# A change to a kernel

A Trainium2 kernel in raw Bass. Each change is traced through the code before it is run; then its result is given, and at the end why.

## The inputs

The reference program's inputs, by name, type and shape:

~~~text
L0_attn_query: float32 [1, 2048, 128]
L0_attn_gain: float32 []
L0_attn_w_q: float32 [128, 128]
L0_attn_w_k: float32 [128, 128]
L0_attn_w_v: float32 [128, 128]
L0_attn_w_o: float32 [128, 128]
L0_ffn_W_r: float32 [128, 128]
L0_ffn_W_k: float32 [128, 128]
L0_ffn_W_v: float32 [128, 128]
L0_ffn_mu_r: float32 [128]
L0_ffn_mu_k: float32 [128]
L1_attn_W1: float32 [128, 128]
L1_attn_b1: float32 [128]
L1_attn_W2: float32 [128, 16]
L1_attn_b2: float32 [16]
L1_attn_W3: float32 [128, 16]
L1_attn_b3: float32 [16]
L1_attn_Wl1: float32 [128, 128]
L1_attn_bl1: float32 [128]
L1_attn_Wl2: float32 [128, 128]
L1_attn_bl2: float32 [128]
L1_attn_Wf1: float32 [256, 128]
L1_attn_bf1: float32 [128]
L1_attn_Wf2: float32 [128, 128]
L1_attn_bf2: float32 [128]
L1_attn_state_init: float32 [1, 128, 16]
L1_attn_A: float32 [128, 16]
L1_ffn_w1_w: float32 [512, 128]
L1_ffn_w1_s: float32 [512]
L1_ffn_w2_w: float32 [512, 128]
L1_ffn_w2_s: float32 [512]
L1_ffn_h1_w: float32 [512, 512]
L1_ffn_h1_s: float32 [512]
L1_ffn_h2_w: float32 [512, 512]
L1_ffn_h2_s: float32 [512]
L1_ffn_w3_w: float32 [128, 512]
L1_ffn_w3_s: float32 [128]
~~~

## The kernel

This version passes the check below. Parts that the changes do not touch are left out, as marked.

~~~python
from contextlib import ExitStack
import numpy as np
import concourse.bass as bass
from concourse import mybir
F32 = mybir.dt.float32
F32R = mybir.dt.float32r
ALU = mybir.AluOpType
ACT = mybir.ActivationFunctionType
AX = mybir.AxisListType
P = 128
CH = 512
HEADS = 16
HD = P // HEADS
NS = 16
GN = 2
NG = NS // GN
EPS_MP = 1e-4
EPS_LN = 1e-5
LN_EXP = "natural_log_exp_and_others"
MU_R, MU_K, BL1, BL2, BF1, BF2, B1, S3, S1, S2, SH1, SH2, B23 = 0, 1, 2, 3, 4, 5, 6, 7, 8, 12, 16, 20, 24
A_COL = 25
GAIN_COL = A_COL + NS
NSMALL = GAIN_COL + 1
def build(nc, t, out):
    x_d = t["x"]
    out_d = out.rearrange("a (n p) c -> (a p) n c", p=P)
    T = x_d.shape[1]
    NCH = T // CH
    NT = T // P
    TPC = CH // P
    HID = t["w_mlp"].shape[2]
    KH = HID // P
    res_gain = 1.0 + 0.5 / np.sqrt(0.5)
    out_gain = 0.5 / np.sqrt(0.5)
    ctx = ExitStack()
    with ctx:
        def sb(name, shape, dt=F32):
            return ctx.enter_context(nc.sbuf_tensor(name, shape, dt))
        def sem(name):
            return ctx.enter_context(nc.semaphore(name))
        ps = ctx.enter_context(nc.psum_tensor("ps", [P, 8, CH], F32))
        ident = sb("ident", [P, P])
        ones = sb("ones", [P, P])
        centre = sb("centre", [P, P])
        centre_r = sb("centre_r", [P, P], F32R)
        ones_n = sb("ones_n", [32, P])
        res_centre = sb("res_centre", [P, P])
        mask = sb("mask", [P, P])
        vec = sb("vec", [P, NSMALL])
        amat, gain = vec[:, A_COL:A_COL + NS], vec[:, GAIN_COL:GAIN_COL + 1]
        mu1 = sb("mu1", [P, 2])
        wa = sb("wa", [P, 4, P])
        wss = sb("wss", [P, 4])
        wnorm = sb("wnorm", [P, 4])
        wqk = sb("wqk", [P, 2, 2 * P], F32R)
        woT = sb("woT", [P, P])
        sm = sb("sm", [P, P])
        smax = sb("smax", [P, 1])
        ssum = sb("ssum", [P, 1])
# ... lines 60 to 68 left out
        w1 = sb("w1", [P, 7, 2, P], F32R)
# ... lines 70 to 77 left out
        NFILL = (nfill + 3) // 4
        LOW_SPANS = ((0, 4), (4, 8), (8, 11))
        NLOW = len(LOW_SPANS)
        DVE_LOWS = 8
# ... lines 82 to 90 left out
        def sb_and_f32(name, width):
            at = -(-nc.sbuf_base // 32) * 32
            rounded = sb(name, [P, 2, width], F32R)
            return rounded, nc.alloc_sbuf_tensor_at(name + "_f32", [P, 2, width], F32, offset=at)
        tr, t_f32 = sb_and_f32("tr", T)
        lr, l_f32 = sb_and_f32("lr", T)
        x1r, x1_f32 = sb_and_f32("x1r", T + 2)
        xr = sb("xr", [P, 2, T], F32R)
        bx1, bs1, bs2, bs3, bx2, bxt, bdl = [sb(n, [P, T]) for n in ("bx1", "bs1", "bs2", "bs3", "bx2", "bxt", "bdl")]
        q_sb = bx1[:, :].rearrange("p (n c) -> p n c", c=P)
        k_sb = bxt[:, :].rearrange("p (n c) -> p n c", c=P)
        sq = bdl[:, :].rearrange("p (n c) -> p n c", c=CH)
        w1raw = bdl[:, T // 2:T // 2 + 7 * P].rearrange("p (w c) -> p w c", c=P)
        FILL = T // HID
        slot = [xr[:, :, :].rearrange("p s (k n) -> p s k n", k=KH),
                x1r[:, :, 2:].rearrange("p s (k n) -> p s k n", k=KH),
                tr[:, :, :].rearrange("p s (k n) -> p s k n", k=KH)]
        vbuf = [b.rearrange("p (k n) -> p k n", k=GN)
                for b in (bx1[:, :], bx2[:, :], x1_f32[:, 0, 2:], x1_f32[:, 1, 2:], bs1[:, :],
                          bs2[:, :], bs3[:, :])]
        NB = len(vbuf)
        zmax = t_f32[:, 1, 0:2 * CH]
        products = l_f32[0:32, 0, :]
        magnitudes = l_f32[:, 1, :]
        D_BANK = (6, 7, 4, 5)
        delta_ps = ps[:, 6:8, :]
        hbuf = [b[:, :].rearrange("p (k n) -> p k n", k=KH) for b in (bs1, bs2)]
        low_max = sb("low_max", [P, NLOW])
        low_any = sb("low_any", [P, 1])
        ld_x = [sem(f"ld_x{c}") for c in range(NCH)]
        ld_f = [sem(f"ld_f{j}") for j in range(NFILL)]
        ld_wa, ld_vec, ld_w0, ld_w1, ld_h0, stored = [
            sem(n) for n in ("ld_wa", "ld_vec", "ld_w0", "ld_w1", "ld_h0", "stored")]
        pads, ident_ok, mask_ok, consts = [sem(n) for n in ("pads", "ident_ok", "mask_ok", "consts")]
        wnorm_ok, wo_step, ws_ok, wT_mm, wqk_hi, wqk_lo, woT_ok = [
            sem(n) for n in ("wnorm_ok", "wo_step", "ws_ok", "wT_mm", "wqk_hi",
# ... lines 127 to 131 left out
        fill_hi0, fill_hi, fill_lo, fill_lo_dve, state_mask = [
            sem(n) for n in ("fill_hi0", "fill_hi", "fill_lo", "fill_lo_dve", "state_mask")]
        x_hi, x_lo, qk_mm, sq_ok, k_ok, ss_ok, nrm_ok, nrm_step, qn_ok = [
            sem(n) for n in ("x_hi", "x_lo", "qk_mm", "sq_ok", "k_ok", "ss_ok", "nrm_ok", "nrm_step", "qn_ok")]
        sc_mm, sm_ok, smax_ok, exp_ok, srec_ok, prob_ok, u_mm, u_ok, m_mm, mix_ok = [
            sem(n) for n in ("sc_mm", "sm_ok", "smax_ok", "exp_ok", "srec_ok", "prob_ok", "u_mm", "u_ok", "m_mm",
                             "mix_ok")]
        y1_mm, y1_sq, y1_var, y1_ln, y1_rs, x1_ok, x1_hi = [
            sem(n) for n in ("y1_mm", "y1_sq", "y1_var", "y1_ln", "y1_rs", "x1_ok", "x1_hi")]
        rk_mm, th_ok, relu_ok, k2_ok, k2_hi, v_mm, p_ok, y2_ok, y2_mm, y2_sq, y2_var, y2_ln, y2_rs = [
            sem(n) for n in ("rk_mm", "th_ok", "relu_ok", "k2_ok", "k2_hi", "v_mm", "p_ok", "y2_ok", "y2_mm", "y2_sq",
                             "y2_var", "y2_ln", "y2_rs")]
        x2_ok, x2_hi, l1_mm, l1_ok, l1_hi, l2_mm, l2_ok, l2_hi = [
            sem(n) for n in ("x2_ok", "x2_hi", "l1_mm", "l1_ok", "l1_hi", "l2_mm", "l2_ok", "l2_hi")]
        f1_mm, f1_ok, f1_hi, xt_mm, xt_ok, xt_hi, d_mm, d_min, d_exp, d_ln, d_ok, d_ps = [
            sem(n) for n in ("f1_mm", "f1_ok", "f1_hi", "xt_mm", "xt_ok", "xt_hi", "d_mm", "d_min", "d_exp", "d_ln",
                             "d_ok", "d_ps")]
        c_mm, c_full, c_hi, c_lo, b_ok, bc_ok, bc_mm, w_ok, o2_ok = [
            sem(n) for n in ("c_mm", "c_full", "c_hi", "c_lo", "b_ok", "bc_ok", "bc_mm", "w_ok", "o2_ok")]
        e_t, e_v, e_zp, e_vp, e_da, e_ch, e_half, e_p, e_add, e_add_last, e_sum = [
            sem(n) for n in ("e_t", "e_v_dve", "e_z_pool", "e_v_pool", "e_da", "e_ch", "e_half", "e_p", "e_add",
                             "e_add_last", "e_sum")]
        y3_sq, y3_cp, y3_var, y3_ln, y3_rs, x3_ok, x3_hi = [
            sem(n) for n in ("y3_sq", "y3_copy", "y3_var", "y3_ln", "y3_rs", "x3_ok", "x3_hi")]
        low_ok, low_mm, low_flag = [sem(n) for n in ("low_ok", "low_mm", "low_flag")]
        x1_lo, k2_lo, x2_lo, l1_lo, l2_lo, f1_lo, xt_lo, x3_lo = [
            sem(n) for n in ("x1_lo", "k2_lo", "x2_lo", "l1_lo", "l2_lo", "f1_lo", "xt_lo", "x3_lo")]
        mlp_mm, m_act, m_full, m_hi, m_lo_p, m_lo_v = [
# ... lines 160 to 162 left out
        def cs(c):
            return slice(c * CH, (c + 1) * CH)
        def full(b):
            return b.bitcast(F32)
        def mm3(dst, w, xs, start=True, stop=True):
            nc.tensor.matmul(dst, w[0], xs[0], start=start, stop=False)
            nc.tensor.matmul(dst, w[0], xs[1], start=False, stop=False)
            return nc.tensor.matmul(dst, w[1], xs[0], start=False, stop=stop)
        def pair(w, *i):
            return w[(slice(None), *i, 0)], w[(slice(None), *i, 1)]
        def parts(b, c, shift=0):
            s = slice(c * CH + shift, (c + 1) * CH + shift)
            return b[:, 0, s], b[:, 1, s]
        def wait_split(eng, lo_sem, c):
            eng.wait_ge(lo_sem, c + 1)
        def v_on_pool(e, j):
            return e % 4 != 0 and 2 < e < NE - 1 and j == 1
        def v_by_dve(last):
            return sum(not v_on_pool(e, j) for e in range(last + 1) for j in range(GN))
        SOFTPLUS_TOP = 30.0
        def group_states(e):
            return [(e % NG) * GN + j for j in range(GN)]
        def pair_tokens(e):
            i = e // NG
            return slice(2 * i * CH, 2 * (i + 1) * CH)
        NE = NG * NCH // 2
        POOL_ADDS = tuple(e for e in range(NE - 1) if e % 2 == 0 or e > NG)
        def adds_up_to(e):
            return sum(a <= e for a in POOL_ADDS)
        NORM_GROUPS = ((0, NCH), (NCH, NCH + 2), (NCH + 2, 2 * NCH))
        def fill_span(j):
            return j * FILL, min((j + 1) * FILL, nfill)
        PAIR = 6 * KH
        RING_BANKS = (6, 7, 0, 1, 2, 3)
        RING = len(RING_BANKS)
        OUT_BANK = 4
        VAR_BANK = (0, 1, 4, 5)
        FLAG_BANK = 7
        def ring(b):
            return ps[:, RING_BANKS[b % RING], :]
        def mtile(i, stage, k, o):
            return PAIR * i + (2 * stage + k) * KH + o
        def mbank(i, stage, k, o):
            if stage == 0:
                return (PAIR + 2 * KH) * i + 2 * (k * KH + o)
            return (PAIR + 2 * KH) * i + 4 * KH + (2 * (stage - 1) + k) * KH + o
        def low_on_dve(n):
            return n % PAIR >= 2 * KH and n % 2 == 1
        def wait_low(eng, n):
            on_dve = sum(low_on_dve(j) for j in range(n + 1))
            eng.wait_ge(m_lo_p, n + 1 - on_dve)
            if on_dve:
                eng.wait_ge(m_lo_v, on_dve)
        def wait_bank(pe, b):
            if b >= RING:
                i, r = divmod(b - RING, PAIR + 2 * KH)
                if r >= 4 * KH:
                    pe.wait_ge(m_act, PAIR * i + r - 2 * KH + 1)
                elif r % 2:
                    pe.wait_ge(m_full, 2 * KH * i + r // 2 + 1)
                else:
                    pe.wait_ge(m_act, PAIR * i + r // 2 + 1)
        block = ctx.enter_context(nc.Block())
        @block.sync
        def _(sp):
            sp.dma_start(wa[:, :, :], t["w_attn"]).then_inc(ld_wa, 16)
            sp.dma_start(vec[:, :], t["small"]).then_inc(ld_vec, 16)
            for c in range(NCH):
                sp.dma_start(bx2[:, cs(c)], x_d[:, cs(c)]).then_inc(ld_x[c], 16)
            sp.dma_start(h0T[:, :], t["state"]).then_inc(ld_h0, 16)
            for j in range(NFILL):
                f0, f1 = fill_span(j)
                if j == 1:
                    sp.dma_start(w0raw[:, :, :], t["w_ffn"]).then_inc(ld_w0, 16)
                    sp.dma_start(w1raw, t["w_ssm"]).then_inc(ld_w1, 16)
                sp.dma_start(wf_raw[:, f0:f1, :], t["w_mlp"][:, f0:f1, :]).then_inc(ld_f[j], 16)
            with sp.Fori(0, NCH) as c:
                sp.wait_ge(o_ok, c * TPC + TPC + 1)
                sp.dma_start(out_d[:, bass.ts(c, TPC), :],
                             bdl[:, bass.ts(c, CH)].rearrange("p (n c) -> p n c", c=P)).then_inc(stored, 16)
            sp.wait_ge(stored, 16 * NCH)
        @block.gpsimd
        def _(pool):
            g = nc.gpsimd
            g.memset(ident[:, :], 0.0).then_inc(pads, 1)
            g.memset(mask[:, :], 0.0).then_inc(pads, 1)
            pool.wait_ge(pads, 2)
            g.affine_select(out=ident[:, :], in_=ident[:, :], compare_op=ALU.not_equal, fill=1.0, base=0,
                            pattern=[[-1, P]], channel_multiplier=1).then_inc(ident_ok, 1)
            m3 = mask[:, :].rearrange("p (h k) -> p h k", k=HD)
            g.affine_select(out=m3, in_=m3, compare_op=ALU.is_ge, fill=-1e30, base=0,
                            pattern=[[-HD, HEADS], [0, HD]], channel_multiplier=1).then_inc(mask_ok, 1)
            pool.wait_ge(mask_ok, 1)
            g.affine_select(out=m3, in_=m3, compare_op=ALU.is_ge, fill=-1e30, base=HD - 1,
                            pattern=[[HD, HEADS], [0, HD]], channel_multiplier=-1).then_inc(mask_ok, 1)
            pool.wait_ge(mask_ok, 2)
            g.memset(one_state[:, :], 0.0).then_inc(state_mask, 1)
            for j in range(3):
                pool.wait_ge(state_mask, j + 1)
                g.affine_select(out=one_state[:, :], in_=one_state[:, :], compare_op=ALU.not_equal, fill=1.0,
                                base=-32 * j, pattern=[[-1, NS]], channel_multiplier=1).then_inc(state_mask, 1)
            pool.wait_ge(ld_h0, 16)
            pool.wait_ge(state_mask, 4)
            g.tensor_copy(h0hi[:, :], h0T[:, :]).then_inc(h0f_ok, 1)
            pool.wait_ge(h0f_ok, 1)
            g.tensor_copy(h0T[0:64, :], full(h0hi[0:64, :])).then_inc(h0f_ok, 1)
            pool.wait_ge(h0f_ok, 2)
            g.tensor_tensor(h0T[64:96, :], h0T[64:96, :], full(h0hi[64:96, :]), ALU.subtract).then_inc(h0f_ok, 1)
            pool.wait_ge(h0f_ok, 3)
            def fill_low(f):
                g.tensor_tensor(wf[:, f, 1, :], wf_raw[:, f, :], full(wf[:, f, 0, :]), ALU.subtract).then_inc(fill_lo, 1)
            def late_fill_low(f):
                pool.wait_ge(fill_hi, f - 2 * FILL + 2)
                fill_low(f)
            f0, f1 = fill_span(0)
            pool.wait_ge(ld_f[0], 16)
            for f in range(f0, f1):
                g.tensor_copy(wf[:, f, 0, :], wf_raw[:, f, :]).then_inc(fill_hi0, 1)
            pool.wait_ge(fill_hi0, FILL)
            def c_parts(c):
                pool.wait_ge(c_full, c + 1)
                g.tensor_copy(tr[0:96, 0, cs(c)], bs3[0:96, cs(c)]).then_inc(c_hi, 1)
                pool.wait_ge(c_hi, c + 1)
                g.tensor_tensor(tr[32:64, 0, cs(c)], bs3[32:64, cs(c)], full(tr[32:64, 0, cs(c)]),
                                ALU.subtract).then_inc(c_lo, 1)
                pool.wait_ge(c_lo, c + 1)
            def direct(c):
                pool.wait_ge(d_ok, c + 1)
                pool.wait_ge(w_ok, c + 1)
                g.tensor_tensor(bxt[:, cs(c)], bxt[:, cs(c)], bdl[:, cs(c)], ALU.mult).then_inc(o2_ok, 1)
            c_parts(0)
            c_parts(1)
            direct(0)
            direct(1)
            pool.wait_ge(o2_ok, 2)
            c_parts(2)
            c_parts(3)
            direct(2)
            direct(3)
            pool.wait_ge(a_ok, 2)
            pool.wait_ge(xt_mm, NCH)
            on_pool = [(e, j, n) for e in range(NE) for j, n in enumerate(group_states(e)) if v_on_pool(e, j)]
            def z_product(r):
                e, j, n = on_pool[r]
                if r:
                    pool.wait_ge(e_vp, r)
                g.tensor_scalar(zmax, bdl[:, pair_tokens(e)], amax[:, n:n + 1], 0.0, ALU.mult,
                                ALU.add).then_inc(e_zp, 1)
# ... lines 311 to 313 left out
            for e in range(NE):
                if r < len(on_pool) and on_pool[r][0] == e + 2:
                    h, j, n = on_pool[r]
                    pool.wait_ge(e_zp, r + 1)
                    pool.wait_ge(e_t, GN * h + j + 1)
                    g.tensor_tensor(vbuf[h % NB][:, j, :], vbuf[h % NB][:, j, :], zmax, ALU.add).then_inc(e_vp, 1)
                    r += 1
                    if r < len(on_pool):
                        z_product(r)
                if e in POOL_ADDS:
                    pool.wait_ge(e_p, e + 1)
                    b = vbuf[e % NB]
                    g.tensor_tensor(b[:, 0, :], b[:, 0, :], b[:, 1, :], ALU.add).then_inc(e_add, 1)
# ... lines 327 to 340 left out
        def _(act):
# ... lines 342 to 352 left out
            def head_sd(h):
                g0, g1 = NORM_GROUPS[h]
                act.wait_ge(ss_ok, g1)
                a.activation(ss[:, g0:g1], ss[:, g0:g1], ACT.Sqrt, scale=1.0 / HD).then_inc(nrm_ok, 1)
# ... lines 357 to 366 left out
            def state_weights(n0, n1):
                for n in range(n0, n1):
                    a.activation(h0sel[:, n, :], h0T[:, :], ACT.Copy, scale=one_state[:, n:n + 1]).then_inc(h0sel_ok, 1)
# ... lines 370 to 381 left out
            act.wait_ge(ld_w1, 16)
            a.activation(w1[:, :, 0, :], w1raw[:, :, :], ACT.Copy).then_inc(w1_hi, 1)
            state_weights(9, 12)
            act.wait_ge(smax_ok, 1)
            a.activation(prob[:, :], sm[:, :], ACT.Exp, bias=smax[:, :], accum_out=ssum[:, :]).then_inc(exp_ok, 1)
            state_weights(12, 15)
            act.wait_ge(u_mm, 1)
            a.activation(u_sb[:, :], ps[:, 1, 0:P], ACT.Copy).then_inc(u_ok, 1)
            state_weights(15, NS)
            def fill_high(f0, f1):
                act.wait_ge(ld_f[f0 // FILL], 16)
                a.activation(wf[:, f0:f1, 0, :], wf_raw[:, f0:f1, :], ACT.Copy).then_inc(fill_hi, 1)
            fill_high(*fill_span(1))
            def rstds(var_sem, ln_sem, rs_sem, buf, bank, chunks=range(NCH)):
                for c in chunks:
                    act.wait_ge(var_sem, c + 1)
                    a.activation(buf[:, cs(c)], ps[:, bank + c, :], ACT.Ln, bias=eps_ln[:, :]).then_inc(ln_sem, 1)
                    act.wait_ge(ln_sem, c + 1)
                    a.activation(buf[:, cs(c)], buf[:, cs(c)], ACT.Exp, scale=-0.5).then_inc(rs_sem, 1)
            def square_and_norm(mm_sem, sq_sem, var_sem, ln_sem, rs_sem):
                def square(c):
                    act.wait_ge(mm_sem, c + 1)
                    a.activation(bs1[:, cs(c)], ps[:, 4 + c, :], ACT.Square).then_inc(sq_sem, 1)
                square(0)
                for c in range(NCH):
                    if c + 1 < NCH:
                        square(c + 1)
                    rstds(var_sem, ln_sem, rs_sem, bs2, 0, [c])
            square_and_norm(y1_mm, y1_sq, y1_var, y1_ln, y1_rs)
            for c in range(NCH):
                act.wait_ge(rk_mm, c + 1)
                act.wait_ge(y1_var, c + 1)
                a.activation(bs1[:, cs(c)], ps[:, c, :], ACT.Tanh, scale=0.5).then_inc(th_ok, 1)
                a.activation(bs2[:, cs(c)], ps[:, 4 + c, :], ACT.Relu).then_inc(relu_ok, 1)
                act.wait_ge(relu_ok, c + 1)
                a.activation(bs3[:, cs(c)], bs2[:, cs(c)], ACT.Square).then_inc(k2_ok, 1)
                if c < nfill - 2 * FILL:
                    fill_high(2 * FILL + c, 2 * FILL + c + 1)
            act.preload_act_table_set(LN_EXP)
            square_and_norm(y2_mm, y2_sq, y2_var, y2_ln, y2_rs)
            act.preload_act_table(ACT.Tanh)
            for c in range(NCH):
                act.wait_ge(l1_mm, c + 1)
                a.activation(bs1[:, cs(c)], ps[:, 4 + c, :], ACT.Relu, bias=vec[:, BL1:BL1 + 1]).then_inc(l1_ok, 1)
            for c in range(NCH):
                act.wait_ge(l2_mm, c + 1)
                a.activation(bs3[:, cs(c)], ps[:, c, :], ACT.Tanh, bias=vec[:, BL2:BL2 + 1]).then_inc(l2_ok, 1)
            act.preload_act_table_set(LN_EXP)
            for c in range(NCH):
                act.wait_ge(f1_mm, c + 1)
                a.activation(bs1[:, cs(c)], ps[:, 4 + c, :], ACT.Relu, bias=vec[:, BF1:BF1 + 1]).then_inc(f1_ok, 1)
            for c in range(NCH):
                act.wait_ge(xt_mm, c + 1)
                a.activation(bxt[:, cs(c)], ps[:, c, :], ACT.Identity, bias=vec[:, BF2:BF2 + 1]).then_inc(xt_ok, 1)
            def log_part(c, count=1):
                s = slice(c * CH, (c + count) * CH)
                act.wait_ge(d_min, c + count)
                a.activation(bs1[:, s], bs1[:, s], ACT.Exp).then_inc(d_exp, count)
                act.wait_ge(d_exp, c + count)
                a.activation(bs1[:, s], bs1[:, s], ACT.Ln, bias=1.0).then_inc(d_ln, count)
            def c_and_b(c, count=1):
                act.wait_ge(c_mm, c + count)
                s = slice(c * CH, (c + count) * CH)
                a.activation(products[:, s].rearrange("p (k n) -> p k n", n=CH), ps[96:128, c:c + count, :],
                             ACT.Identity, bias=vec[96:128, B23:B23 + 1]).then_inc(b_ok, count)
                a.activation(bs3[0:96, s].rearrange("p (k n) -> p k n", n=CH), ps[0:96, c:c + count, :],
                             ACT.Identity, bias=vec[0:96, B23:B23 + 1]).then_inc(c_full, count)
            def state_t(e):
                if e == 0:
                    act.wait_ge(d_ok, 2)
                if e == 4:
                    act.wait_ge(d_ok, NCH)
                if e == 6:
                    act.wait_ge(c_lo, NCH)
                if e >= NB:
                    act.wait_ge(e_sum, 2 * (e - NB + 1))
                for j, n in enumerate(group_states(e)):
                    a.activation(vbuf[e % NB][:, j, :], bdl[:, pair_tokens(e)], ACT.Exp,
                                 scale=amin[:, n:n + 1]).then_inc(e_t, 1)
            def state_da(e):
                on_pool = (e + 1) * GN - v_by_dve(e)
                act.wait_ge(e_v, v_by_dve(e))
                if on_pool:
                    act.wait_ge(e_vp, on_pool)
                a.activation(vbuf[e % NB][:, :, :], vbuf[e % NB][:, :, :], ACT.Exp, scale=-1.0, bias=1.0).then_inc(e_da, 1)
            def low_magnitude(j):
                f0, f1 = LOW_SPANS[j]
                act.wait_ge(fill_lo_dve, min(f1, DVE_LOWS))
                if f1 > DVE_LOWS:
                    act.wait_ge(fill_lo, f1 - DVE_LOWS)
                if j:
                    act.wait_ge(low_ok, j)
                a.activation(magnitudes[:, 0:(f1 - f0) * HID].rearrange("p (f c) -> p f c", c=HID),
                             full(wf[:, f0:f1, 1, :]), ACT.Abs, accum_out=low_max[:, j:j + 1]).then_inc(low_ok, 1)
            def y3_square(c):
                act.wait_ge(e_sum, 2 * NG * (c // 2 + 1) - 1 + c % 2)
                a.activation(bdl[:, cs(c)], ps[:, 4 + c % 2, :], ACT.Square).then_inc(y3_sq, 1)
            def y3_log(c):
                act.wait_ge(y3_var, c + 1)
                a.activation(bdl[:, cs(c)], ps[:, VAR_BANK[c], :], ACT.Ln, bias=eps_ln[:, :]).then_inc(y3_ln, 1)
            def y3_rstd(c):
                act.wait_ge(y3_ln, c + 1)
                a.activation(bdl[:, cs(c)], bdl[:, cs(c)], ACT.Exp, scale=-0.5).then_inc(y3_rs, 1)
# ... lines 485 to 513 left out
            def norm_sd(i, k):
                act.wait_ge(o_mv, 2 * i + k + 1)
                a.activation(rstd[:, k, :], mv[:, k, :, 1], ACT.Sqrt, scale=1.0 / P, bias=eps_ln[:, :]).then_inc(o_sd, 1)
            act.wait_ge(e_sum, 2 * (NE - 3))
            for i in range(NCH // 2):
                for stage, s in ((0, S1), (1, SH1), (2, SH2)):
# ... lines 520 to 523 left out
                    for k in range(2):
# ... lines 525 to 527 left out
                        for o in range(KH):
# ... lines 529 to 532 left out
                            a.activation(hbuf[k][:, o, :], ring(mbank(i, stage, k, o)),
                                         ACT.Gelu if stage else ACT.Silu,
                                         scale=vec[:, s + o:s + o + 1]).then_inc(m_act, 1)
                    if i > 0 and stage == 0:
                        norm_sd(i - 1, 0)
                        norm_sd(i - 1, 1)
            act.preload_act_table(ACT.Sqrt)
            norm_sd(NCH // 2 - 1, 0)
            norm_sd(NCH // 2 - 1, 1)
        @block.vector
        def _(dve):
            v = nc.vector
            v.memset(ones[:, :], 1.0 / P).then_inc(o_ok, 1)
            dve.wait_ge(o_ok, 1)
            v.memset(ones_n[:, :], 1.0).then_inc(consts, 1)
            v.memset(full(x1r[:, :, 0:2]), 0.0).then_inc(consts, 1)
            v.memset(eps_ln[:, :], EPS_LN).then_inc(consts, 1)
            dve.wait_ge(ident_ok, 1)
            v.tensor_scalar(centre[:, :], ident[:, :], 1.0 / P, None, ALU.subtract).then_inc(consts, 1)
            dve.wait_ge(consts, 4)
            v.tensor_copy(centre_r[:, :], centre[:, :]).then_inc(consts, 1)
            v.tensor_scalar(res_centre[:, :], centre[:, :], float(res_gain), None, ALU.mult).then_inc(consts, 1)
            def x_high(c):
                dve.wait_ge(ld_x[c], 16)
                v.tensor_copy(xr[:, 0, cs(c)], bx2[:, cs(c)]).then_inc(x_hi, 1)
            def x_low(c):
                dve.wait_ge(x_hi, c + 1)
                v.tensor_tensor(xr[:, 1, cs(c)], bx2[:, cs(c)], full(xr[:, 0, cs(c)]), ALU.subtract).then_inc(x_lo, 1)
            dve.wait_ge(wnorm_ok, 5)
            v.tensor_scalar(wnorm[:, :], wnorm[:, :], float(np.sqrt(P) * EPS_MP), None, ALU.add).then_inc(wnorm_ok, 1)
            dve.wait_ge(wnorm_ok, 6)
            v.reciprocal(wnorm[:, :], wnorm[:, :]).then_inc(wnorm_ok, 1)
            dve.wait_ge(wnorm_ok, 7)
            dve.wait_ge(ld_vec, 16)
            v.tensor_scalar(wnorm[:, :], wnorm[:, :], gain, None, ALU.mult).then_inc(wnorm_ok, 1)
            dve.wait_ge(wnorm_ok, 8)
            for i in range(4):
                v.tensor_scalar(wa[:, i, :], wa[:, i, :], wnorm[:, i:i + 1], None, ALU.mult).then_inc(ws_ok, 1)
            v.tensor_scalar(mu1[:, :], vec[:, MU_R:MU_R + 2], -1.0, 1.0, ALU.mult, ALU.add).then_inc(mu1_ok, 1)
            x_high(0)
            x_low(0)
            dve.wait_ge(wqk_hi, 1)
            v.tensor_tensor(wqk[:, 1, :], ps[:, 7, 0:2 * P], full(wqk[:, 0, :]), ALU.subtract).then_inc(wqk_lo, 1)
            for c in range(1, NCH):
                x_high(c)
                x_low(c)
            def centre_output_weights():
                dve.wait_ge(woT_ok, 1)
                v.tensor_reduce(mrow[:, :], woT[:, :], AX.X, ALU.add).then_inc(wo_step, 1)
                dve.wait_ge(wo_step, 1)
                v.tensor_scalar(mrow[:, :], mrow[:, :], 1.0 / P, None, ALU.mult).then_inc(wo_step, 1)
                dve.wait_ge(wo_step, 2)
                v.tensor_scalar(woT[:, :], woT[:, :], mrow[:, :], None, ALU.subtract).then_inc(wo_step, 1)
            def head_norms(h):
                s = slice(*NORM_GROUPS[h])
                dve.wait_ge(nrm_ok, h + 1)
                v.tensor_scalar(ss[:, s], ss[:, s], EPS_MP, None, ALU.add).then_inc(nrm_step, 1)
                dve.wait_ge(nrm_step, 3 * h + 1)
                v.tensor_tensor(qkrec[:, s], ss[:, s, :, 0, :], ss[:, s, :, 1, :], ALU.mult).then_inc(nrm_step, 1)
                dve.wait_ge(nrm_step, 3 * h + 2)
                v.reciprocal(qkrec[:, s], qkrec[:, s]).then_inc(nrm_step, 1)
            def normalise_q(h):
                s = slice(2 * h, 2 * h + 2)
                n = slice(4 * h, 4 * h + 4)
                dve.wait_ge(nrm_step, 3 * max(1, h))
                dve.wait_ge(k_ok, 2 * h + 2)
                qh = ps[:, s, :].rearrange("p b (t w c) -> p (b t) w c", t=2, w=2)[:, :, 0, :]
                r = qkrec[:, s].rearrange("p a b (h e) -> p (a b) h e", e=1).broadcast_to([P, 4, HEADS, HD])
                v.tensor_tensor(q_sb[:, n, :].rearrange("p n (h e) -> p n h e", e=HD),
                                qh.rearrange("p n (h e) -> p n h e", e=HD), r, ALU.mult).then_inc(qn_ok, 1)
            for p in range(2 * NCH):
                dve.wait_ge(sq_ok, p + 1)
# ... lines 605 to 617 left out
            def fill_low(f):
                if f < FILL:
                    dve.wait_ge(fill_hi0, f + 1)
                else:
                    dve.wait_ge(fill_hi, 1)
                v.tensor_tensor(wf[:, f, 1, :], wf_raw[:, f, :], full(wf[:, f, 0, :]),
                                ALU.subtract).then_inc(fill_lo_dve, 1)
# ... lines 625 to 630 left out
            dve.wait_ge(sm_ok, 1)
            v.tensor_reduce(smax[:, :], sm[:, :], AX.X, ALU.max, negate=True).then_inc(smax_ok, 1)
            dve.wait_ge(exp_ok, 1)
            v.reciprocal(srec[:, :], ssum[:, :]).then_inc(srec_ok, 1)
            dve.wait_ge(srec_ok, 1)
            v.tensor_scalar(prob[:, :], prob[:, :], srec[:, :], None, ALU.mult).then_inc(prob_ok, 1)
            dve.wait_ge(m_mm, 1)
            dve.wait_ge(consts, 6)
# ... lines 639 to 642 left out
            dve.wait_ge(mix_ok, 2)
            v.tensor_tensor(mixr[:, 1, :], mix[:, :], full(mixr[:, 0, :]), ALU.subtract).then_inc(mix_ok, 1)
            dve.wait_ge(w0_hi, 1)
            v.tensor_tensor(w0[:, :, 1, :], w0f[:, :, :], full(w0[:, :, 0, :]), ALU.subtract).then_inc(w0_lo, 1)
            dve.wait_ge(w1_hi, 1)
            v.tensor_tensor(w1[:, :, 1, :], w1raw[:, :, :], full(w1[:, :, 0, :]), ALU.subtract).then_inc(w1_lo, 1)
            v.tensor_scalar(amin[:, :], amat[:, :], 0.0, None, ALU.min).then_inc(a_ok, 1)
            v.tensor_scalar(amax[:, :], amat[:, :], 0.0, None, ALU.max).then_inc(a_ok, 1)
            for f in range(2, DVE_LOWS):
                fill_low(f)
            def split(full_sem, hi_sem, lo_sem, full_buf, dst, c):
                hi, lo = dst(c)
                dve.wait_ge(full_sem, c + 1)
                v.tensor_copy(hi, full_buf[:, cs(c)]).then_inc(hi_sem, 1)
                dve.wait_ge(hi_sem, c + 1)
                v.tensor_tensor(lo, full_buf[:, cs(c)], full(hi), ALU.subtract).then_inc(lo_sem, 1)
            for c in range(NCH):
                dve.wait_ge(y1_rs, c + 1)
                v.tensor_tensor(bx1[:, cs(c)], ps[:, 4 + c, :], bs2[:, cs(c)], ALU.mult).then_inc(x1_ok, 1)
                split(x1_ok, x1_hi, x1_lo, bx1, lambda c: parts(x1r, c, 2), c)
            def gate(c):
                dve.wait_ge(v_mm, c + 1)
                dve.wait_ge(th_ok, c + 1)
                v.scalar_tensor_tensor(bs1[:, cs(c)], bs1[:, cs(c)], 1.0, ps[:, c, :], ALU.add,
                                       ALU.mult).then_inc(p_ok, 1)
                dve.wait_ge(p_ok, c + 1)
                wait_split(dve, k2_lo, c)
                v.scalar_tensor_tensor(bs3[:, cs(c)], bs1[:, cs(c)], 0.5, bx1[:, cs(c)], ALU.mult,
                                       ALU.add).then_inc(y2_ok, 1)
            def split_k2(c):
                split(k2_ok, k2_hi, k2_lo, bs3, lambda c: parts(tr, c), c)
            split_k2(0)
            for c in range(1, NCH):
                split_k2(c)
                gate(c - 1)
            gate(NCH - 1)
            for c in range(NCH):
                dve.wait_ge(y2_rs, c + 1)
                v.tensor_tensor(bx2[:, cs(c)], ps[:, 4 + c, :], bs2[:, cs(c)], ALU.mult).then_inc(x2_ok, 1)
                split(x2_ok, x2_hi, x2_lo, bx2, lambda c: parts(xr, c), c)
            for c in range(NCH):
                split(l1_ok, l1_hi, l1_lo, bs1, lambda c: parts(tr, c), c)
            for c in range(NCH):
                split(l2_ok, l2_hi, l2_lo, bs3, lambda c: parts(lr, c), c)
            for c in range(NCH):
                split(f1_ok, f1_hi, f1_lo, bs1, lambda c: parts(tr, c), c)
            for c in range(NCH):
                split(xt_ok, xt_hi, xt_lo, bxt, lambda c: parts(x1r, c, 2), c)
            def bounded(c):
                dve.wait_ge(d_mm, c + 1)
                v.tensor_scalar(bs1[:, cs(c)], ps[:, D_BANK[c], :], vec[:, B1:B1 + 1], SOFTPLUS_TOP, ALU.add,
                                ALU.min).then_inc(d_min, 1)
            def step_size(c):
                dve.wait_ge(d_ln, c + 1)
                v.scalar_tensor_tensor(bdl[:, cs(c)], ps[:, D_BANK[c], :], vec[:, B1:B1 + 1], bs1[:, cs(c)],
                                       ALU.add, ALU.max).then_inc(d_ok, 1)
            def c_times_b(c):
                dve.wait_ge(b_ok, c + 1)
                dve.wait_ge(c_full, c + 1)
                v.scalar_tensor_tensor(products[:, cs(c)], ps[0:32, c, :], vec[0:32, B23:B23 + 1], products[:, cs(c)],
                                       ALU.add, ALU.mult).then_inc(bc_ok, 1)
            def weighted(c):
                dve.wait_ge(bc_mm, c + 1)
                v.tensor_tensor(bxt[:, cs(c)], bxt[:, cs(c)], ps[:, c, :], ALU.mult).then_inc(w_ok, 1)
            def state_v(e):
                for j, n in enumerate(group_states(e)):
                    if not v_on_pool(e, j):
                        dve.wait_ge(e_t, GN * e + j + 1)
                        tile = vbuf[e % NB][:, j, :].rearrange("p (k n) -> p k n", n=CH)
                        v.scalar_tensor_tensor(tile, delta_ps, amax[:, n:n + 1], tile, ALU.mult,
                                               ALU.add).then_inc(e_v, 1)
            def state_p_half(e, j):
                dve.wait_ge(e_da, e + 1)
                if j:
                    dve.wait_ge(e_half, 1)
                else:
                    dve.wait_ge(e_ch, e + 1)
                half = v.tensor_tensor(vbuf[e % NB][:, j, :].rearrange("p (k n) -> p k n", n=CH),
                                       vbuf[e % NB][:, j, :].rearrange("p (k n) -> p k n", n=CH),
                                       ps[:, 2 * j:2 * j + 2, :], ALU.mult)
                if not j:
                    half.then_inc(e_p, 1)
            def state_p(e):
                dve.wait_ge(e_da, e + 1)
                dve.wait_ge(e_ch, e + 1)
                v.tensor_tensor(vbuf[e % NB].rearrange("p j (k n) -> p (j k) n", n=CH),
                                vbuf[e % NB].rearrange("p j (k n) -> p (j k) n", n=CH), ps[:, 0:4, :],
                                ALU.mult).then_inc(e_p, 1)
            def y3_copy(c):
                dve.wait_ge(y3_sq, c + 1)
                v.tensor_copy(bxt[:, cs(c)], ps[:, 4 + c % 2, :]).then_inc(y3_cp, 1)
            def x3(c):
                dve.wait_ge(y3_rs, c + 1)
                v.tensor_tensor(bxt[:, cs(c)], bxt[:, cs(c)], bdl[:, cs(c)], ALU.mult).then_inc(x3_ok, 1)
                split(x3_ok, x3_hi, x3_lo, bxt, lambda c: parts(lr, c), c)
            bounded(0)
# ... lines 739 to 785 left out
                def gate_tile(o):
                    dve.wait_ge(m_act, mtile(i, stage, k, o) + 1)
                    v.scalar_tensor_tensor(hbuf[k][:, o, :], ring(mbank(i, stage, k, o) + 1),
                                           vec[:, S2 + o:S2 + o + 1], hbuf[k][:, o, :], ALU.mult,
                                           ALU.mult).then_inc(m_full, 1)
# ... lines 791 to 806 left out
            def residual(i, k):
                dve.wait_ge(o_mm, 2 * i + k + 1)
                v.scalar_tensor_tensor(bs3[:, k * CH:(k + 1) * CH], ps[:, OUT_BANK + k, :], vec[:, S3:S3 + 1],
                                       bxt[:, cs(2 * i + k)], ALU.mult, ALU.add).then_inc(o_y, 1)
# ... lines 811 to 827 left out
            def normalise(i, k):
                dve.wait_ge(o_sd, 2 * i + k + 1)
                v.reciprocal(rstd[:, k, :], rstd[:, k, :]).then_inc(o_rs, 1)
                dve.wait_ge(o_rs, 2 * i + k + 1)
                dve.wait_ge(o_stat, (2 * i + k) * 5 + 5)
                yt = ps[:, OUT_BANK + k, :].rearrange("p (n c) -> p n c", c=P)
                for n in range(TPC):
                    v.tensor_scalar(bdl[:, bass.ds((2 * i + k) * CH + n * P, P)], yt[:, n, :],
                                    mv[:, k, n, 0:1], rstd[:, k, n:n + 1], ALU.subtract,
                                    ALU.mult).then_inc(o_ok, 1)
# ... lines 838 to 861 left out
        def _(pe):
# ... lines 863 to 885 left out
            pe.wait_ge(wo_step, 3)
            m.matmul(ps[:, 1, 0:P], prob[:, :], woT[:, :], start=True, stop=True).then_inc(u_mm, 1)
            pe.wait_ge(u_ok, 1)
            pe.wait_ge(ws_ok, 4)
            m.matmul(ps[:, 2, 0:P], wa[:, 3, :], u_sb[:, :], start=True, stop=True).then_inc(m_mm, 1)
            def over_channels(src_sem, dst_sem, w, buf, bank, c):
                pe.wait_ge(src_sem, c + 1)
                m.matmul(ps[:, bank + c, :], w[:, :], buf[:, cs(c)], start=True, stop=True).then_inc(dst_sem, 1)
            def y1(c):
                mm3(ps[:, 4 + c, :], (mixr[:, 0, :], mixr[:, 1, :]), parts(xr, c)).then_inc(y1_mm, 1)
            def y1_variance(c):
                over_channels(y1_sq, y1_var, ones, bs1, 0, c)
# ... lines 898 to 905 left out
            def rk(c):
                wait_split(pe, x1_lo, c)
                for bank, w in ((c, 0), (4 + c, 2)):
                    mm3(ps[:, bank, :], pair(w0, w), parts(x1r, c, 2), stop=False)
                    last = mm3(ps[:, bank, :], pair(w0, w + 1), parts(x1r, c, 1), start=False)
                last.then_inc(rk_mm, 1)
            def value(c):
                wait_split(pe, k2_lo, c)
                mm3(ps[:, c, :], pair(w0, 4), parts(tr, c)).then_inc(v_mm, 1)
            def y2(c):
                over_channels(y2_ok, y2_mm, centre, bs3, 4, c)
            def y2_variance(c):
                over_channels(y2_sq, y2_var, ones, bs1, 0, c)
# ... lines 919 to 924 left out
            value(1)
            y2(0)
            value(2)
            y2(1)
            y2_variance(0)
            value(3)
            y2(2)
            y2_variance(1)
            y2(3)
            y2_variance(2)
            y2_variance(3)
            pe.wait_ge(w1_lo, 1)
            for c in range(NCH):
                wait_split(pe, x2_lo, c)
                mm3(ps[:, 4 + c, :], pair(w1, 0), parts(xr, c)).then_inc(l1_mm, 1)
            for c in range(NCH):
                wait_split(pe, l1_lo, c)
                mm3(ps[:, c, :], pair(w1, 1), parts(tr, c)).then_inc(l2_mm, 1)
            for c in range(NCH):
                mm3(ps[:, 4 + c, :], pair(w1, 2), parts(xr, c), stop=False)
                wait_split(pe, l2_lo, c)
                mm3(ps[:, 4 + c, :], pair(w1, 3), parts(lr, c), start=False).then_inc(f1_mm, 1)
            for c in range(NCH):
                wait_split(pe, f1_lo, c)
                mm3(ps[:, c, :], pair(w1, 4), parts(tr, c)).then_inc(xt_mm, 1)
            for c in range(NCH):
                wait_split(pe, xt_lo, c)
                mm3(ps[:, D_BANK[c], :], pair(w1, 5), parts(x1r, c, 2)).then_inc(d_mm, 1)
                mm3(ps[:, c, :], pair(w1, 6), parts(x1r, c, 2)).then_inc(c_mm, 1)
            def b_times_c(c):
                pe.wait_ge(bc_ok, c + 1)
                m.matmul(ps[:, c, :], ones_n[:, :], products[:, cs(c)], start=True, stop=True).then_inc(bc_mm, 1)
            def state_ch(e, sem_done=e_ch, states=range(GN)):
                for j in states:
                    for k in range(2):
                        last = m.matmul(ps[:, 2 * j + k, :], h0sel[:, group_states(e)[j], :],
                                        tr[0:96, 0, cs(2 * (e // NG) + k)], start=True, stop=True)
                last.then_inc(sem_done, 1)
            def state_first(c):
                pe.wait_ge(o2_ok, c + 1)
                for h in range(2):
                    m.matmul(ps[:, 4 + c % 2, :], centre_r[:, :], xr[:, h, cs(c)], start=False, stop=False)
                m.matmul(ps[:, 4 + c % 2, :], centre[:, :], bxt[:, cs(c)], start=False, stop=False)
            def state_sum(e):
# ... lines 969 to 973 left out
                for k in range(2):
                    if e == 0:
                        pe.wait_ge(d_ok, k + 3)
                    if e == NG:
                        pe.wait_ge(y3_cp, k + 1)
# ... lines 979 to 983 left out
            def y3_variance(c):
                pe.wait_ge(y3_sq, c + 1)
                if VAR_BANK[c] >= 4:
                    pe.wait_ge(y3_cp, c + 1)
                m.matmul(ps[:, VAR_BANK[c], :], ones[:, :], bdl[:, cs(c)], start=True, stop=True).then_inc(y3_var, 1)
            def delta_copy(c):
                pe.wait_ge(d_ok, c + 1)
                if c >= 2:
                    pe.wait_ge(e_v, v_by_dve(NG - 1))
                m.matmul(ps[:, 6 + c % 2, :], ident[:, :], bdl[:, cs(c)], start=True, stop=True).then_inc(d_ps, 1)
            b_times_c(0)
            delta_copy(0)
# ... lines 996 to 1035 left out
            def product(low_weights, dst, f, wo, x, start=True, stop=True):
                m.matmul(dst, wf[:, f, 0, wo], x[0], start=start, stop=False)
                last = m.matmul(dst, wf[:, f, 0, wo], x[1], start=False, stop=stop and not low_weights)
                if low_weights:
                    last = m.matmul(dst, wf[:, f, 1, wo], x[0], start=False, stop=stop)
                return last
            def gated(low_weights, i, k, tiles):
                wait_split(pe, x3_lo, 2 * i + k)
                for o in tiles:
                    wo = slice(o * P, (o + 1) * P)
                    for f in range(2):
                        b = mbank(i, 0, k, o) + f
                        wait_bank(pe, b)
                        last = product(low_weights, ring(b), f, wo, parts(lr, 2 * i + k))
                    last.then_inc(mlp_mm, 1)
# ... lines 1051 to 1062 left out
            def output(low_weights, i, k):
                src = slot[(4 + k) % 3]
                if i > 0:
                    pe.wait_ge(o_ok, (2 * i - 1 + k) * TPC + 1)
                else:
                    pe.wait_ge(y3_ln, NCH)
                for kk in range(KH):
                    wait_low(pe, mtile(i, 2, k, kk))
                    last = product(low_weights, ps[:, OUT_BANK + k, :], 2, slice(kk * P, (kk + 1) * P),
                                   (src[:, 0, kk, :], src[:, 1, kk, :]), start=(kk == 0), stop=(kk == KH - 1))
                last.then_inc(o_mm, 1)
            def token_major(i, k):
                pe.wait_ge(o_y, 2 * i + k + 1)
                for n in range(TPC):
                    last = m.transpose(ps[:, OUT_BANK + k, n * P:(n + 1) * P],
                                       bs3[:, k * CH + n * P:k * CH + (n + 1) * P], ident[:, :])
                last.then_inc(o_T, 1)
# ... lines 1080 to 1117 left out
def layout(d):
    import numpy as _np
    def columns(name):
        a = d[name]
        return a.reshape(-1, P).T
# ... lines 1123 to 1128 left out
    for r in (0, 32, 64):
        small[r:r + NS, B23] = d["L1_attn_b3"]
    small[96:96 + NS, B23] = d["L1_attn_b2"]
    small[:, A_COL:A_COL + NS] = d["L1_attn_A"]
    small[:, GAIN_COL] = d["L0_attn_gain"]
    w_ssm = _np.zeros((P, 7, P), _np.float32)
    for i, w in enumerate((d["L1_attn_Wl1"], d["L1_attn_Wl2"], d["L1_attn_Wf1"][:P], d["L1_attn_Wf1"][P:],
                           d["L1_attn_Wf2"], d["L1_attn_W1"])):
        w_ssm[:, i] = w
    for r in (0, 32, 64):
        w_ssm[:, 6, r:r + NS] = d["L1_attn_W3"]
    w_ssm[:, 6, 96:96 + NS] = d["L1_attn_W2"]
    state = _np.zeros((96, P), _np.float32)
    for r in (0, 32, 64):
        state[r:r + NS] = d["L1_attn_state_init"][0].T
    hid = d["L1_ffn_w1_w"].shape[0]
    def blocks(w):
        return w.T.reshape(-1, P, w.shape[0]).transpose(1, 0, 2)
    w_mlp = _np.concatenate([blocks(d["L1_ffn_w1_w"]), blocks(d["L1_ffn_w2_w"]),
                             blocks(d["L1_ffn_w3_w"]).reshape(P, 1, hid), blocks(d["L1_ffn_h1_w"]),
                             blocks(d["L1_ffn_h2_w"])], axis=1)
    return {
        "x": d["L0_attn_query"].reshape(-1, P).T,
        "w_attn": _np.stack([d["L0_attn_" + n] for n in ("w_q", "w_k", "w_o", "w_v")], axis=1),
        "small": small,
        "w_ffn": _np.stack([d["L0_ffn_" + n].T for n in ("W_r", "W_k", "W_v")], axis=1),
        "w_ssm": w_ssm,
        "state": state,
        "w_mlp": w_mlp,
    }
def kernel(**inputs):
    import numpy as _np
    import concourse.bacc as _bacc
    from concourse import mybir as _mybir
    from concourse.bass_utils import run_bass_kernel_spmd as _run
    nc = _bacc.Bacc("TRN2", target_bir_lowering=False, num_devices=1)
    arrays, tensors = {}, {}
    for name, a in layout({k: _np.asarray(a) for k, a in inputs.items()}).items():
        a = _np.ascontiguousarray(a)
        arrays[f"in_{name}_dram"] = a
        tensors[name] = nc.dram_tensor(f"in_{name}_dram", a.shape, _mybir.dt.from_np(a.dtype),
                                       kind="ExternalInput").ap()
    shape = inputs["L0_attn_query"].shape
    out = nc.dram_tensor("out_0_dram", tuple(shape), _mybir.dt.float32, kind="ExternalOutput").ap()
    build(nc, tensors, out)
    r = _run(nc, [arrays], core_ids=[0])
    return r.results[0]["out_0_dram"]
~~~

## The check

Each version is built for the chip and then run in the instruction-level simulator with its race detector on. The run must end, and the outputs must be finite and agree with the reference within bounds. A version can fail by a data race, a semaphore race, a deadlock, NaN or inf, wrong values, a read of memory that it has not written, or a refusal by the build. The simulator fills memory that was never written with NaN and refuses most reads of bytes that still belong to an earlier tile.

## Change 1, to the kernel above

~~~diff
--- before.py
+++ after.py
@@ -21,6 +21,7 @@
 A_COL = 25
 GAIN_COL = A_COL + NS
 NSMALL = GAIN_COL + 1
+BIAS_ROWS = 33
 def build(nc, t, out):
     x_d = t["x"]
     out_d = out.rearrange("a (n p) c -> (a p) n c", p=P)
@@ -44,6 +45,8 @@
         centre = sb("centre", [P, P])
         centre_r = sb("centre_r", [P, P], F32R)
         ones_n = sb("ones_n", [32, P])
+        bias_row = sb("bias_row", [BIAS_ROWS, 2, P], F32R)
+        ones_row = sb("ones_row", [BIAS_ROWS, P], F32R)
         res_centre = sb("res_centre", [P, P])
         mask = sb("mask", [P, P])
         vec = sb("vec", [P, NSMALL])
@@ -111,6 +114,7 @@
         NB = len(vbuf)
         zmax = t_f32[:, 1, 0:2 * CH]
         products = l_f32[0:32, 0, :]
+        bias_raw = l_f32[0:BIAS_ROWS, 0, 0:2 * P].rearrange("p (j c) -> p j c", c=P)
         magnitudes = l_f32[:, 1, :]
         D_BANK = (6, 7, 4, 5)
         delta_ps = ps[:, 6:8, :]
@@ -141,10 +145,11 @@
         rk_mm, th_ok, relu_ok, k2_ok, k2_hi, v_mm, p_ok, y2_ok, y2_mm, y2_sq, y2_var, y2_ln, y2_rs = [
             sem(n) for n in ("rk_mm", "th_ok", "relu_ok", "k2_ok", "k2_hi", "v_mm", "p_ok", "y2_ok", "y2_mm", "y2_sq",
                              "y2_var", "y2_ln", "y2_rs")]
-        x2_ok, x2_hi, l1_mm, l1_ok, l1_hi, l2_mm, l2_ok, l2_hi = [
-            sem(n) for n in ("x2_ok", "x2_hi", "l1_mm", "l1_ok", "l1_hi", "l2_mm", "l2_ok", "l2_hi")]
-        f1_mm, f1_ok, f1_hi, xt_mm, xt_ok, xt_hi, d_mm, d_min, d_exp, d_ln, d_ok, d_ps = [
-            sem(n) for n in ("f1_mm", "f1_ok", "f1_hi", "xt_mm", "xt_ok", "xt_hi", "d_mm", "d_min", "d_exp", "d_ln",
+        ld_bias, bias_ok, ones_row_ok = [sem(n) for n in ("ld_bias", "bias_ok", "ones_row_ok")]
+        x2_ok, x2_hi, l1_mm, l1_hi, l2_mm, l2_ok, l2_hi = [
+            sem(n) for n in ("x2_ok", "x2_hi", "l1_mm", "l1_hi", "l2_mm", "l2_ok", "l2_hi")]
+        f1_mm, f1_hi, xt_mm, xt_ok, xt_hi, d_mm, d_min, d_exp, d_ln, d_ok, d_ps = [
+            sem(n) for n in ("f1_mm", "f1_hi", "xt_mm", "xt_ok", "xt_hi", "d_mm", "d_min", "d_exp", "d_ln",
                              "d_ok", "d_ps")]
         c_mm, c_full, c_hi, c_lo, b_ok, bc_ok, bc_mm, w_ok, o2_ok = [
             sem(n) for n in ("c_mm", "c_full", "c_hi", "c_lo", "b_ok", "bc_ok", "bc_mm", "w_ok", "o2_ok")]
@@ -230,6 +235,7 @@
             for c in range(NCH):
                 sp.dma_start(bx2[:, cs(c)], x_d[:, cs(c)]).then_inc(ld_x[c], 16)
             sp.dma_start(h0T[:, :], t["state"]).then_inc(ld_h0, 16)
+            sp.dma_start(bias_raw[:, :, :], t["bias"]).then_inc(ld_bias, 16)
             for j in range(NFILL):
                 f0, f1 = fill_span(j)
                 if j == 1:
@@ -269,6 +275,13 @@
             pool.wait_ge(h0f_ok, 2)
             g.tensor_tensor(h0T[64:96, :], h0T[64:96, :], full(h0hi[64:96, :]), ALU.subtract).then_inc(h0f_ok, 1)
             pool.wait_ge(h0f_ok, 3)
+            pool.wait_ge(ld_bias, 16)
+            g.tensor_copy(bias_row[:, :, :], bias_raw[:, :, :]).then_inc(bias_ok, 1)
+            pool.wait_ge(bias_ok, 1)
+            low = BIAS_ROWS - 1
+            g.tensor_tensor(bias_row[low:, :, :], bias_raw[low:, :, :], full(bias_row[low:, :, :]),
+                            ALU.subtract).then_inc(bias_ok, 1)
+            pool.wait_ge(bias_ok, 2)
             def fill_low(f):
                 g.tensor_tensor(wf[:, f, 1, :], wf_raw[:, f, :], full(wf[:, f, 0, :]), ALU.subtract).then_inc(fill_lo, 1)
             def late_fill_low(f):
@@ -422,14 +435,14 @@
             act.preload_act_table(ACT.Tanh)
             for c in range(NCH):
                 act.wait_ge(l1_mm, c + 1)
-                a.activation(bs1[:, cs(c)], ps[:, 4 + c, :], ACT.Relu, bias=vec[:, BL1:BL1 + 1]).then_inc(l1_ok, 1)
+                a.activation(tr[:, 0, cs(c)], ps[:, 4 + c, :], ACT.Relu).then_inc(l1_hi, 1)
             for c in range(NCH):
                 act.wait_ge(l2_mm, c + 1)
                 a.activation(bs3[:, cs(c)], ps[:, c, :], ACT.Tanh, bias=vec[:, BL2:BL2 + 1]).then_inc(l2_ok, 1)
             act.preload_act_table_set(LN_EXP)
             for c in range(NCH):
                 act.wait_ge(f1_mm, c + 1)
-                a.activation(bs1[:, cs(c)], ps[:, 4 + c, :], ACT.Relu, bias=vec[:, BF1:BF1 + 1]).then_inc(f1_ok, 1)
+                a.activation(tr[:, 0, cs(c)], ps[:, 4 + c, :], ACT.Relu).then_inc(f1_hi, 1)
             for c in range(NCH):
                 act.wait_ge(xt_mm, c + 1)
                 a.activation(bxt[:, cs(c)], ps[:, c, :], ACT.Identity, bias=vec[:, BF2:BF2 + 1]).then_inc(xt_ok, 1)
@@ -547,6 +560,7 @@
             v.memset(ones_n[:, :], 1.0).then_inc(consts, 1)
             v.memset(full(x1r[:, :, 0:2]), 0.0).then_inc(consts, 1)
             v.memset(eps_ln[:, :], EPS_LN).then_inc(consts, 1)
+            v.tensor_scalar(ones_row[:, :], ones[0:BIAS_ROWS, :], float(P), None, ALU.mult).then_inc(ones_row_ok, 1)
             dve.wait_ge(ident_ok, 1)
             v.tensor_scalar(centre[:, :], ident[:, :], 1.0 / P, None, ALU.subtract).then_inc(consts, 1)
             dve.wait_ge(consts, 4)
@@ -680,12 +694,16 @@
                 dve.wait_ge(y2_rs, c + 1)
                 v.tensor_tensor(bx2[:, cs(c)], ps[:, 4 + c, :], bs2[:, cs(c)], ALU.mult).then_inc(x2_ok, 1)
                 split(x2_ok, x2_hi, x2_lo, bx2, lambda c: parts(xr, c), c)
-            for c in range(NCH):
-                split(l1_ok, l1_hi, l1_lo, bs1, lambda c: parts(tr, c), c)
+            def relu_low(hi_sem, lo_sem, c):
+                dve.wait_ge(hi_sem, c + 1)
+                v.scalar_tensor_tensor(tr[:, 1, cs(c)], ps[:, 4 + c, :], 0.0, full(tr[:, 0, cs(c)]), ALU.max,
+                                       ALU.subtract).then_inc(lo_sem, 1)
+            for c in range(NCH):
+                relu_low(l1_hi, l1_lo, c)
             for c in range(NCH):
                 split(l2_ok, l2_hi, l2_lo, bs3, lambda c: parts(lr, c), c)
             for c in range(NCH):
-                split(f1_ok, f1_hi, f1_lo, bs1, lambda c: parts(tr, c), c)
+                relu_low(f1_hi, f1_lo, c)
             for c in range(NCH):
                 split(xt_ok, xt_hi, xt_lo, bxt, lambda c: parts(x1r, c, 2), c)
             def bounded(c):
@@ -934,16 +952,37 @@
             y2_variance(2)
             y2_variance(3)
             pe.wait_ge(w1_lo, 1)
-            for c in range(NCH):
-                wait_split(pe, x2_lo, c)
-                mm3(ps[:, 4 + c, :], pair(w1, 0), parts(xr, c)).then_inc(l1_mm, 1)
-            for c in range(NCH):
+            def bias(c, j):
+                row = ones_row[:, :].rearrange("p (n c) -> p n c", n=1).broadcast_to([BIAS_ROWS, TPC, P])
+                m.matmul(ps[:, 4 + c, :].rearrange("p (n c) -> p n c", c=P), bias_row[:, j, :], row, start=True, stop=False)
+            def l2(c):
                 wait_split(pe, l1_lo, c)
                 mm3(ps[:, c, :], pair(w1, 1), parts(tr, c)).then_inc(l2_mm, 1)
-            for c in range(NCH):
-                mm3(ps[:, 4 + c, :], pair(w1, 2), parts(xr, c), stop=False)
+            def f1_of_x(c):
+                bias(c, 1)
+                mm3(ps[:, 4 + c, :], pair(w1, 2), parts(xr, c), start=False, stop=False)
+            def f1_of_l2(c):
                 wait_split(pe, l2_lo, c)
                 mm3(ps[:, 4 + c, :], pair(w1, 3), parts(lr, c), start=False).then_inc(f1_mm, 1)
+            pe.wait_ge(bias_ok, 2)
+            pe.wait_ge(ones_row_ok, 1)
+            for c in range(NCH):
+                pe.wait_ge(x2_ok, c + 1)
+                bias(c, 0)
+                wait_split(pe, x2_lo, c)
+                mm3(ps[:, 4 + c, :], pair(w1, 0), parts(xr, c), start=False).then_inc(l1_mm, 1)
+            l2(0)
+            l2(1)
+            f1_of_x(0)
+            l2(2)
+            f1_of_x(1)
+            l2(3)
+            f1_of_l2(0)
+            f1_of_x(2)
+            f1_of_l2(1)
+            f1_of_x(3)
+            f1_of_l2(2)
+            f1_of_l2(3)
             for c in range(NCH):
                 wait_split(pe, f1_lo, c)
                 mm3(ps[:, c, :], pair(w1, 4), parts(tr, c)).then_inc(xt_mm, 1)
@@ -1138,6 +1177,10 @@
     for r in (0, 32, 64):
         w_ssm[:, 6, r:r + NS] = d["L1_attn_W3"]
     w_ssm[:, 6, 96:96 + NS] = d["L1_attn_W2"]
+    bias = _np.zeros((BIAS_ROWS, 2, P), _np.float32)
+    for r in (0, BIAS_ROWS - 1):
+        bias[r, 0] = d["L1_attn_bl1"].reshape(-1)
+        bias[r, 1] = d["L1_attn_bf1"].reshape(-1)
     state = _np.zeros((96, P), _np.float32)
     for r in (0, 32, 64):
         state[r:r + NS] = d["L1_attn_state_init"][0].T
@@ -1154,6 +1197,7 @@
         "w_ffn": _np.stack([d["L0_ffn_" + n].T for n in ("W_r", "W_k", "W_v")], axis=1),
         "w_ssm": w_ssm,
         "state": state,
+        "bias": bias,
         "w_mlp": w_mlp,
     }
 def kernel(**inputs):
~~~

### Trace

1. Hunks in order.
- `BIAS_ROWS = 33`.
- New SBUF tensors `bias_row` [33,2,128] and `ones_row` [33,128], both F32R.
- `bias_raw`, a view of `l_f32` rows 0..32, half 0, columns 0..255.
- Semaphores `ld_bias, bias_ok, ones_row_ok` are added; `l1_ok` and `f1_ok` are removed.
- SP: one more load, on `ld_bias`.
- Pool: a copy and a one-row subtract, both on `bias_ok`.
- ACT: the two Relus write `tr[:, 0, cs(c)]` and increment `l1_hi`/`f1_hi`; their bias operand is gone.
- DVE: `ones_row` is made; `relu_low` replaces two `split` loops.
- PE: `bias` matmuls into banks 4..7, and a new order of l2 and f1.
- `layout`: the array "bias".

2. Sizes. Banks `4 + c` and four `D_BANK` entries give NCH = 4, T = 2048, TPC = 4. `LOW_SPANS` ends at 11 blocks, so KH = 4 and HID = 512. The new tensors cost 1024 + 512 bytes per partition. Several allocations are in omitted lines, so the total cannot be formed; growth is 1.5 KiB.

3. Who else owns the bytes of `bias_raw`? They lie in `lr`/`l_f32`, allocated after the omitted allocation lines. The printed aliases are `products` and `magnitudes`, and `magnitudes` is half 1. The printed early code neither reads nor writes half 0 of `lr`. Its first printed writer is `split(l2_ok, l2_hi, l2_lo, bs3, lambda c: parts(lr, c), c)`. That needs `l2_ok`, from `l2_mm`, from a PE stream that has passed `pe.wait_ge(bias_ok, 2)`. Both Pool reads are complete by then, so the overwrite is ordered.

4. Pool. `pool.wait_ge(ld_bias, 16)` takes the full increment of one DMA. The copy writes all 33 rows and `bias_ok` becomes 1. After `pool.wait_ge(bias_ok, 1)` the subtract works on row 32 only: out and in1 are the same row, element by element, in one pass. `bias_ok` becomes 2. Row 0 holds the rounded bias, rows 1..31 zeros from `_np.zeros`, and row 32 bias minus rounded bias, because `layout` fills `(0, BIAS_ROWS - 1)`, which is 0 and 32. Does the subtract read an unwritten row? No, the copy covered row 32. All operands are SBUF and start at partition 32.

5. `ones_row`. DVE has passed `dve.wait_ge(o_ok, 1)`, so `ones` is 1/128; times 128 gives exactly 1.0. It has its own semaphore, so the counts `consts` 4 and 6 are unchanged. PE waits `ones_row_ok` 1.

6. The bias matmul. Stationary `bias_row[:, j, :]` is [33,128]; the moving operand [33,1,128] is broadcast to [33,4,128], 512 columns through a zero step; the output [128,4,128] is one 2 KiB bank. Contraction is 33 on both sides from partition 0, both F32R, both written as F32R by their producers. The result is hi + lo for each output channel, the same in every column, which is the per-partition bias formerly added by ACT. `start=True` on 128 output partitions clears the bits of the bank in all four quadrants and overwrites, so the following `start=False` products add (the Trainium skill, PSUM). For f1, x and l2 parts both use `start=False`. The l2 matmuls between them use banks 1..3 and do not clear bank 4..7 bits.

7. Bank 4+c before l1. The last reader is the x2 multiply, `v.tensor_tensor(bx2[:, cs(c)], ps[:, 4 + c, :], ...).then_inc(x2_ok, 1)`; `pe.wait_ge(x2_ok, c + 1)` precedes `bias(c, 0)`. The earlier ACT Square of that bank is behind y2_sq, y2_var and y2_rs, which that multiply waited for. At c = 0 and c = 3 alike the bank is free.

8. Now bank 4+c has two readers after l1: ACT Relu, then DVE `relu_low`. Can they collide? `dve.wait_ge(hi_sem, c + 1)` puts DVE after ACT's completion on that bank; ACT meanwhile reads bank 4+c+1. Can f1 overwrite the bank while DVE still reads it? Here the removed split would have read bs1, not the bank, so this edge is new. The order is l2(0), l2(1), f1_of_x(0): `l1_lo` ≥ 2, bank 4 needs 1. Then l2(2), f1_of_x(1): 3, bank 5 needs 2. l2(3) makes it 4 before f1_of_x(2) and (3). Every overwrite is covered.

9. After f1, DVE reads banks 4..7 again. The next writers are `mm3(ps[:, D_BANK[c], :], ...)`, first bank 6. The xt loop has already waited `f1_lo` up to 4, and each increment completes the DVE read, itself after ACT's. Closed.

10. `tr` reuse. For l1, ACT writes half 0 after `l1_mm`, in a PE stream past all `value` matmuls, which read the k2 split; DVE's own k2 reads ended at `k2_lo`. For f1, ACT writes `tr[:, 0, cs(c)]` after `f1_mm` c+1. f1_of_l2(0) follows l2(3), so all l2 reads of `tr` are done, since matmuls complete in program order (the Trainium skill, TensorE). DVE's read of half 0 ended with `l1_lo`, which l2 waited. DVE's f1 write of half 1 waits `f1_hi`, hence the same. Then Pool's `c_parts` and `zmax` touch this memory only behind `c_full` or `xt_mm` NCH, after all xt matmuls. Closed.

11. Values of `relu_low`: max(ps, 0) − hi, with hi the rounded Relu of the same bank. That is the old low part. One input is PSUM, the other SBUF, so the warning on two PSUM inputs does not apply. The output is F32R SBUF.

12. Removed names. `l1_ok` and `f1_ok` have no printed wait left. `bs1` is no longer written here; its next use, `bounded`, writes it before `log_part` reads. The old `bs1` reader, y2_variance, is behind x2_ok, far before `d_mm`.

13. Deadlock walk. PE issues l1 0..3 needing x2_lo 1..4; DVE finishes the whole x2 loop with no dependence on l1. ACT makes `l1_hi` 1..4, DVE `l1_lo` 1..4, PE l2(0..3). ACT Tanh c needs `l2_mm` c+1, all issued before the first `l2_lo` wait, at f1_of_l2(0). DVE then splits l2 0..3, `l2_lo` 4. f1_of_l2(1), (2), (3) need 2, 3, 4. ACT f1 starts after its four Tanhs, DVE f1 after its four splits. No cycle. Pool's new wait depends only on the SP load.

14. Bank c before l2: ACT's Ln of y2 read it, behind y2_rs and x2_ok. Before xt(c): ACT's Tanh precedes its f1 Relu, and `f1_lo` follows that. Ordered.

15. Weighing. No fault is met. The riskiest new access is DVE's `relu_low` read of banks 4..7 beside the early f1 bias matmul; `wait_split(pe, l1_lo, c)` in `l2`, with l2 running ahead of f1_of_x, closes it. What remains is the unprintable space total and the omitted allocations. The forecast is a pass.

Verdict before the run: it passes the check (chance of passing: 87 in 100).

### Result

The version passed the check. It also gave the right result on a Trainium2 chip.

## Why change 1 passed

A near version failed with a data race:

~~~text
PsumBankConflict: PSUM bank conflict (core 0): PE WRITE(ps) and the earlier DVE READ(ps) both use PSUM bank 4, partitions 0-31, and nothing orders them: the earlier instruction is DVE instruction #97 and engine PE is only synchronized with DVE instructions through #96.
Prior Instruction I-1030 : DVE TensorTensor wait:S[y2_rs]>=1 out=[dt.float32@bx2_set:[[2048, 128], [1, 512]]] in=[dt.float32@ps_set+2048:[[4096, 128], [1, 512]], dt.float32@bs2_set:[[2048, 128], [1, 512]]] op=AluOpType.mult  update:S[x2_ok]++1
[cut]
~~~

From that version to this one:

~~~diff
--- before.py
+++ after.py
@@ -968,4 +968,5 @@
             pe.wait_ge(ones_row_ok, 1)
             for c in range(NCH):
+                pe.wait_ge(x2_ok, c + 1)
                 bias(c, 0)
                 wait_split(pe, x2_lo, c)
~~~

The place most easily broken is the `bias(c, 0)` write into bank `4 + c`. It now comes before `wait_split(pe, x2_lo, c)`, so without another wait it could run while DVE's x2 multiply still reads that bank: `v.tensor_tensor(bx2[:, cs(c)], ps[:, 4 + c, :], bs2[:, cs(c)], ALU.mult).then_inc(x2_ok, 1)`. The line that keeps it right is `pe.wait_ge(x2_ok, c + 1)` just before the bias matmul.

The near version lacks only that line. Its message names a PE write and the earlier DVE read of bank 4: `wait:S[y2_rs]>=1`, `op=AluOpType.mult`, `update:S[x2_ok]++1`, which is this multiply at c = 0. PE was ordered only through DVE #96, likely the last `y2_ok` increment of `gate(NCH - 1)`; the multiply is #97.

Before the change, l1's first write to the bank followed `wait_split(pe, x2_lo, c)`. DVE makes `x2_lo` after waiting on `x2_ok` in `split`, so the read was covered.

The deciding rule, from the message and from the Trainium skill's PSUM page: two engines may not access one bank and quadrant at once without an order.

The later bank uses also hold: `relu_low` reads after ACT's `l1_hi`, and each `f1_of_x(c)` follows `l2(c)`, which waits `l1_lo`.

The trace in hindsight. Step 7 decided it: it named the x2 multiply as the last reader of the bank and quoted the very wait that the near version lacks. Step 15 ranked the `relu_low` read as riskiest, and that edge is also sound.

Step 6 is false in one number: "The l2 matmuls between them use banks 1..3". The order is l2(0), l2(1), f1_of_x(0), l2(2), f1_of_x(1), l2(3), f1_of_l2(0). The l2 matmuls between an x part and its l2 part use banks 2 and 3 only. The conclusion stands.

Steps 2 and 15 left the space total and omitted allocations open; the pass settles that the build accepts them.

To carry over. When a new first matmul of an accumulation group is put ahead of an existing wait, check whether that wait also protected the PSUM bank from its last reader on another engine, and find the wait that now covers that read.
